# A change to a kernel

A Trainium2 kernel in raw Bass. Each change is traced through the code before it is run; then its result is given, and at the end why.

## The inputs

From the reference program:

~~~python
kernel_name = 'mk_xattn_ffn_d1_seqx_r8_7d802f'
~~~

The reference program's inputs, by name, type and shape:

~~~text
x: float32 [8, 56, 128]
ctx_768: float32 [8, 1500, 96]
L0_xattn_Wq: float32 [128, 512]
L0_xattn_Wk: float32 [96, 512]
L0_xattn_Wv: float32 [96, 512]
L0_xattn_Wout: float32 [512, 128]
L0_xattn_bout: float32 [128]
L0_ffn_clip_x: float32 [1]
L0_ffn_clip_down: float32 [1]
L0_ffn_w_gate: float32 [352, 128]
L0_ffn_w_up: float32 [352, 128]
L0_ffn_w_down: float32 [128, 352]
~~~

## The kernel

This version passes the check below. Parts that the changes do not touch are left out, as marked.

~~~python
import concourse.bass as bass
from concourse import mybir
from contextlib import ExitStack
F32 = mybir.dt.float32
F32R = mybir.dt.float32r
BF16 = mybir.dt.bfloat16
ACT = mybir.ActivationFunctionType
ALU = mybir.AluOpType
AX = mybir.AxisListType
B, S, D = 8, 56, 128
M, C = 1500, 96
H, DH = 8, 64
F = 352
KT = 125
T = M // KT
HQ = H * S
G = 4
GQ = HQ // G
MC = 500
NM = M // MC
CHUNKS = G * NM
PAIRS = B // 2
# ... lines 23 to 31 stand in the diff
SCALE = DH ** -0.5
EPS = 1e-5
QMAX = 127.0
# ... lines 35 to 40 stand in the diff
    with stack:
        def sb(name, shape, dt=F32):
            return stack.enter_context(nc.sbuf_tensor(name, shape, dt))
        def ps(name, cols=512, dt=F32):
            return stack.enter_context(nc.psum_tensor(name, [128, cols], dt))
        def sem(name):
            return stack.enter_context(nc.semaphore(name))
# ... lines 48 to 52 left out
        wvo = sb("wvo", [C, H, D])
        bout = sb("bout", [TOK, D])
        clips = sb("clips", [128, 2])
        sig127 = sb("sig127", [128, 2])
        x_in = sb("x_in", [TOK, PAIRS, D])
        xb = sb("xb", [TOK, PAIRS, D])
# ... lines 59 to 63 left out
        minus_half = sb("minus_half", [TOK, PAIRS])
        xn = sb("xn", [TOK, PAIRS, D])
        xnT = sb("xnT", [D, ALLTOK])
        x1_now = sb("x1_now", [TOK, D])
        x1 = sb("x1", [TOK, PAIRS, D])
# ... lines 69 to 83 stand in the diff
        e_hi = sb("e_hi", [KT, RING, HQ], F32R)
        e_lo = sb("e_lo", [KT, RING, HQ], F32R)
        den_t = sb("den_t", [32, HQ])
        inv_t = sb("inv_t", [C, HQ // 32])
# ... lines 88 to 118 left out
        p_s = [ps(f"p_s{i}") for i in range(2)]
        p_m = ps("p_m", NM * 512)
        p_o = [ps(f"p_o{i}") for i in range(2)]
        p_x = ps("p_x")
        p_mb = [p_m[:, 512 * i:512 * i + 512] for i in range(NM)]
        q_banks = [p_s[0], p_s[1], p_o[0], p_o[1]]
        g_banks = [p_s[0], p_s[1], p_x]
        u_banks = p_mb
        xh_banks = [p_o[0], p_s[1]]
        y_banks = [p_o[0], p_o[1]]
# ... lines 129 to 135 stand in the diff
            w_step w_step2 w_quantised wT_made wT_copied
            xhT_made x1T_made x1T_copied xmax3_step xmax_step xmax_spread xscale_made x_raised x_quantised
            gate_made up_made up2_made silu_made h_made last_h_made h_step hmax_ready hmax_spread hs_made
            h_step2 h_raised h_quantised y_made y_step out_stored""".split()
        sems = {n: sem(n) for n in names}
# ... lines 141 to 192 stand in the diff
        @block.gpsimd
        def _(pool):
            pool.memset(ident[:, :], 0.0).then_inc(s.ident_made, 1)
            pool.wait_ge(s.ident_made, 1)
            pool.memset(minus_half[:, :], -0.5).then_inc(s.consts_made, 1)
            pool.wait_ge(s.consts_made, 1)
            pool.affine_select(out=ident[:, :], in_=ident[:, :], compare_op=ALU.not_equal, fill=1.0,
                               base=0, pattern=[[-1, 128]], channel_multiplier=1).then_inc(s.ident_made, 1)
# ... lines 201 to 239 stand in the diff
            pool.wait_ge(s.up2_made, 1)
            for cols in HALVES:
                pool.tensor_tensor(hh[0:96, 2, cols], silu[0:96, 2, cols], up2[:, cols], ALU.mult)\
                    .then_inc(s.last_h_made, 1)
        @block.scalar
        def _(act):
# ... lines 246 to 253 left out
            for k in range(2):
                act.wait_ge(s.wqk_made, k + 1)
                act.activation(wqk[:, 4 * k:4 * k + 4, :],
                               p_mb[k][:, 0:4 * C].rearrange("p (h c) -> p h c", c=C), ACT.Copy)\
                    .then_inc(s.wqk_copied, 1)
                if k == 0:
                    act.wait_ge(s.xnT_made, 1)
# ... lines 261 to 268 stand in the diff
                act.activation(e_full[0:C, 0, g * GQ:(g + 1) * GQ], q_banks[g][0:C, 0:GQ], ACT.Copy)\
                    .then_inc(s.first_q_full_made, 1)
            act.wait_ge(s.bias_loaded, 48)
# ... lines 272 to 278 stand in the diff
                if h == H - DVE_HEADS - 1:
                    row_copy(0, slice(0, 3 * GQ))
# ... lines 281 to 324 stand in the diff
                if k < 2:
                    act.activation(dst, src[:, 0:F], ACT.Copy).then_inc(s.wT_copied, 1)
                else:
                    act.activation(dst[:, 0:2, :], src[:, 0:2 * D].rearrange("p (f n) -> p f n", n=D), ACT.Copy)
                    act.activation(dst[0:96, 2, :], src[0:96, 2 * D:3 * D], ACT.Copy).then_inc(s.wT_copied, 1)
            act.activation(warm[:, :], sig127[0:1, :], ACT.Silu)
            act.wait_ge(s.x1T_made, 1)
            act.activation(x1T[:, :], p_s[0][:, 0:ALLTOK], ACT.Copy).then_inc(s.x1T_copied, 1)
# ... lines 333 to 341 left out
            for f, (f0, fn) in enumerate(FT):
                act.wait_ge(s.gate_made, f + 1)
                act.activation(silu[0:fn, f, :], g_banks[f][0:fn, 0:ALLTOK], ACT.Silu,
                               scale=xscale[0:fn, f:f + 1]).then_inc(s.silu_made, 1)
# ... lines 346 to 354 left out
        def _(dve):
# ... lines 356 to 362 left out
            for p in range(PAIRS):
                last = dve.bn_stats(stats[:, p, :], x_in[:, p, :])
            last.then_inc(s.ln_step, 1)
            dve.wait_ge(s.ln_step, 1)
            for p in range(PAIRS):
                last = dve.bn_aggr(mv[:, p, :], stats[:, p, :])
            last.then_inc(s.ln_step, 1)
            dve.wait_ge(s.ln_step, 2)
            dve.tensor_scalar(veps[:, :], mv[:, :, 1], EPS, None, ALU.add).then_inc(s.ln_step, 1)
# ... lines 372 to 416 stand in the diff
                    dve.wait_ge(s.pv_done, T * b + T)
                    dve.transpose(den_t[:, :], p_o[par][C:128, 0:HQ]).then_inc(s.norm_step, 1)
                elif step == 1:
                    dve.wait_ge(s.norm_step, done + 1)
                    dve.reciprocal(inv_t[0:32, :], den_t[:, :].rearrange("p (k j) -> p k j", j=32)[:, :, 0])\
                        .then_inc(s.norm_step, 1)
                elif step == 2:
                    dve.wait_ge(s.norm_step, done + 2)
                    dve.tensor_copy(inv_t[32:64, :], inv_t[0:32, :]).then_inc(s.norm_step, 1)
                    dve.tensor_copy(inv_t[64:96, :], inv_t[0:32, :]).then_inc(s.norm_step, 1)
                elif step == 3:
                    dve.wait_ge(s.norm_step, done + 4)
                    dve.transpose(inv[:, :], inv_t[:, :].unsqueeze(2).to_broadcast([C, HQ // 32, 32]))\
                        .then_inc(s.norm_step, 1)
                else:
                    dve.wait_ge(s.norm_step, done + 5)
                    dve.tensor_tensor(attn[:, :, par, :], p_o[par][0:C, 0:HQ].rearrange("p (h i) -> p h i", i=S),
                                      inv[:, :].rearrange("p (h i) -> p h i", i=S), ALU.mult)\
                        .then_inc(s.attn_made, 1)
            def normalise_last():
                step = norm_half
# ... lines 438 to 454 left out
                def scale(k, cols, blocks, heads):
# ... lines 456 to 459 left out
                dve.wait_ge(s.pv_done, T * B)
# ... lines 461 to 469 left out
                scale(*halves[1])
            def residual(p, step, last=False):
# ... lines 472 to 478 stand in the diff
                    dve.bn_stats(stats2[:, :], x1_now[:, :]).then_inc(s.ln2_step, 1)
# ... lines 480 to 487 stand in the diff
                else:
                    dve.wait_ge(s.ln2_step, 5 * p + 2)
                    dve.tensor_scalar(veps2[:, :], mv2[:, 1:2], EPS, None, ALU.add).then_inc(s.veps2_made, 1)
            def layernorm2(p):
                dve.tensor_scalar(x1_now[:, :], x1_now[:, :], mv2[:, 0:1], None, ALU.subtract)\
                    .then_inc(s.x_centred, 1)
# ... lines 494 to 501 stand in the diff
                    dve.reduce_max(wmax[:, k:k + 2], w[:, 0:2, :], AX.X, apply_absolute_value=True)
                    dve.reduce_max(wmax[0:96, k + 2:k + 3], w[0:96, 2, :], AX.X, apply_absolute_value=True)
                dve.reduce_max(wmax[:, 6:7], wd[:, :], AX.X, apply_absolute_value=True).then_inc(s.w_step, 1)
                dve.wait_ge(s.w_step, 2)
                dve.tensor_scalar(wscale[:, :], wmax[:, :], 1.0 / QMAX, None, ALU.mult).then_inc(s.w_step, 1)
                dve.wait_ge(s.w_step, 3)
                dve.reciprocal(winv[:, :], wscale[:, :]).then_inc(s.w_step, 1)
# ... lines 509 to 512 left out
                for w, q, r, cols in jobs:
                    dve.tensor_scalar(wt1[0:w.shape[0], cols], w, r, ROUND, ALU.mult, ALU.add).then_inc(s.w_step, 1)
                for n, (w, q, r, cols) in enumerate(jobs):
                    fn = w.shape[0]
                    dve.wait_ge(s.w_step, 5 + n)
                    dve.tensor_scalar(wt2[0:fn, cols], wt1[0:fn, cols], ROUND, QMAX, ALU.subtract, ALU.min)\
                        .then_inc(s.w_step2, 1)
                for n, (w, q, r, cols) in enumerate(jobs):
# ... lines 521 to 532 stand in the diff
                    dve.wait_ge(s.clip_exp, 1)
# ... lines 534 to 558 stand in the diff
            normalise_last()
            for step in range(4):
                residual(PAIRS - 1, step, last=True)
            dve.wait_ge(s.ln2_step, 5 * PAIRS - 3)
            dve.tensor_scalar(x1_now[:, :], x1_now[:, :], mv2[:, 0:1], None, ALU.subtract).then_inc(s.xmax_step, 1)
            dve.wait_ge(s.xmax_step, 2)
            dve.reduce_max(xmax1[:, :], x1_now[:, :], AX.X, apply_absolute_value=True).then_inc(s.xmax_step, 1)
            dve.wait_ge(s.pow2_made, PAIRS)
            newton(dve, rstd2[:, :], nt2[:, :], veps2[:, :], s.ln2_step, 5 * (PAIRS - 1) + 2)
            dve.tensor_scalar(xmax[:, 3:4], xmax1[:, :], rstd2[:, :], -0.5, ALU.mult, ALU.mult).then_inc(s.xmax_step, 1)
            dve.tensor_scalar(xh[:, PAIRS - 1, :], x1_now[:, :], rstd2[:, :], -0.5, ALU.mult, ALU.mult)\
                .then_inc(s.xh_made, 1)
            dve.wait_ge(s.xmax_spread, 1)
            dve.reduce_max(xs[:, 0:1], p_mb[0][:, 0:2 * TOK], AX.X).then_inc(s.xmax_step, 1)
# ... lines 573 to 604 left out
            for k, cols in enumerate(HALVES):
                dve.wait_ge(s.last_h_made, k + 1)
                last = largest(2 + k, 2, cols)
# ... lines 608 to 639 left out
        def _(pe):
# ... lines 641 to 647 left out
            for h in range(H):
                last = pe.matmul(p_mb[h // 4][:, (h % 4) * C:(h % 4 + 1) * C], wqT[:, h, :], wkT[:, h, :],
                                 start=True, stop=True)
                if h % 4 == 3:
                    last.then_inc(s.wqk_made, 1)
                if h == 3:
# ... lines 654 to 706 stand in the diff
                last.then_inc(s.projected, 1)
            def project_last(p):
                for h in range(H):
                    pe.wait_ge(s.last_attn_made, 1 + h // 4)
                    last = pe.matmul(p_x[0:TOK, 0:D], attn[:, h, :, :].rearrange("c b i -> c (b i)"), wvo[:, h, :],
                                     start=(h == 0), stop=(h == H - 1))
                last.then_inc(s.projected, 1)
            def weights_vo(k):
                if k == 0:
                    pe.wait_ge(s.vo_loaded, 32)
                else:
                    pe.wait_ge(s.wvo_copied, k)
                for j in range(4):
                    last = pe.matmul(p_x[0:C, j * D:(j + 1) * D], wvT[:, 4 * k + j, :], wout[:, 4 * k + j, :],
                                     start=True, stop=True)
                last.then_inc(s.wvo_made, 1)
            def transpose_weights(k):
                o = p_mb[k].bitcast(BF16)
                for f, (f0, fn) in enumerate(FT):
                    if k < 2:
                        last = pe.transpose(o[:, f0:f0 + fn], (wg_q, wu_q)[k][0:fn, f, :], ident16[0:fn, 0:fn])
                    else:
                        last = pe.transpose(o[0:fn, f * D:(f + 1) * D], wd_q[:, f0:f0 + fn], ident16[:, :])
                last.then_inc(s.wT_made, 1)
# ... lines 731 to 742 left out
            for h in range(H):
                if h % 4 == 0:
                    pe.wait_ge(s.wqk_copied, h // 4 + 1)
                last = pe.matmul(q_banks[h // 2][0:C, (h % 2) * S:(h % 2 + 1) * S], wqk[:, h, :],
                                 xnT[:, 0:S], start=True, stop=True)
                if h % 2:
                    last.then_inc(s.first_q_made, 1)
            for p in range(1, PAIRS):
                pe.wait_ge(s.xn_made, p + 1)
                last = pe.transpose(p_x[:, p * TOK:(p + 1) * TOK], xn[:, p, :], ident[0:TOK, 0:TOK])
            last.then_inc(s.xnT_made, 1)
# ... lines 754 to 760 stand in the diff
                    if g == G - 1 and k == 1:
                        pe.wait_ge(s.max_made, G - 1)
                        for i in range(G - 1):
# ... lines 764 to 799 stand in the diff
                pe.transpose(xh_banks[p // 2][:, p * TOK:(p + 1) * TOK], xh[:, p, :], ident[0:TOK, 0:TOK])
                pe.transpose(p_s[0][:, p * TOK:(p + 1) * TOK], x1[:, p, :], ident[0:TOK, 0:TOK])
# ... lines 802 to 811 left out
            pe.wait_ge(s.xh_made, PAIRS)
# ... lines 813 to 830 left out
            for f, (f0, fn) in enumerate(FT):
                pe.wait_ge(s.h_quantised, f + 1)
                for k, cols in enumerate(HALVES):
                    last = pe.matmul(y_banks[k][:, 0:ALLTOK // 2], wdT[0:fn, f, :], hq[0:fn, f, cols],
                                     start=(f == 0), stop=(f == 2))
                    if f == 2:
                        last.then_inc(s.y_made, 1)
def newton(dve, r, t, v, step, n):
    dve.tensor_tensor(t, r, r, ALU.mult).then_inc(step, 1)
    dve.wait_ge(step, n + 1)
    dve.tensor_tensor(t, t, v, ALU.mult).then_inc(step, 1)
    dve.wait_ge(step, n + 2)
    dve.scalar_tensor_tensor(r, t, 3.0, r, ALU.subtract, ALU.mult).then_inc(step, 1)
    dve.wait_ge(step, n + 3)
def kernel(x, ctx_768, L0_xattn_Wq, L0_xattn_Wk, L0_xattn_Wv, L0_xattn_Wout, L0_xattn_bout,
# ... lines 846 to 849 left out
    a = {k: np.asarray(v) for k, v in locals().items() if k not in ("np", "bacc", "run_bass_kernel_spmd")}
    ctx = a["ctx_768"]
# ... lines 852 to 858 stand in the diff
        "wout_d": a["L0_xattn_Wout"].reshape(H, DH, D).transpose(1, 0, 2),
        "bout_d": np.broadcast_to(a["L0_xattn_bout"][None], (TOK, D)),
# ... lines 861 to 872 left out
~~~

## The check

Each version is built for the chip and then run in the instruction-level simulator with its race detector on. The run must end, and the outputs must be finite and agree with the reference within bounds. A version can fail by a data race, a semaphore race, a deadlock, NaN or inf, wrong values, a read of memory that it has not written, or a refusal by the build. The simulator fills memory that was never written with NaN and refuses most reads of bytes that still belong to an earlier tile.

## Change 1, to the kernel above

~~~diff
--- before.py
+++ after.py
@@ -23,9 +23,11 @@
 TOK = 2 * S
 ALLTOK = B * S
 LAG = 3
-CTX_STEPS = (4, 6, 7, 9)
-CHUNK_PLAN = (0, 2, 1, 2, 1, 2, 1, 2, 1)
-FIRST_CHUNK_PLAN = (0, 0, 2, 2, 1, 2, 2, 1, 2)
+NATIVE = (2, 5, 8, 11)
+SPLIT = tuple(t for t in range(T) if t not in NATIVE)
+NS, NN = len(SPLIT), len(NATIVE)
+HALF_S = NS // 2
+FIRST_CHUNK_PLAN = (0, 1, 1, 1, 1, 1, 1, 2, 2, 2)
 FIRST_QUERY_PLAN = (1, 2, 2, 3)
 DVE_HEADS = 2
 RING = 4
@@ -35,6 +37,16 @@
 ROUND = 1.5 * 2.0 ** 23
 HALVES = [slice(0, ALLTOK // 2), slice(ALLTOK // 2, ALLTOK)]
 FT = [(0, 128), (128, 128), (256, 96)]
+def chunks_at(b, t):
+    if t >= T - 2:
+        return [(b + 2, t - (T - 2))] if b + 2 < B else []
+    if b + 1 >= B:
+        return []
+    if b == 0:
+        return [(1, c) for c in range(sum(FIRST_CHUNK_PLAN[:t]), sum(FIRST_CHUNK_PLAN[:t + 1]))]
+    return [(b + 1, t + 2)]
+def splits_before(n):
+    return NS * (n // T) + sum(t < n % T for t in SPLIT)
 def program(nc, x_d, ctxT_d, ctx_d, wqT_d, wkT_d, wvT_d, wout_d, bout_d, clipx_d, clipd_d,
             wg_d, wu_d, wd_d, out_d):
     stack = ExitStack()
@@ -69,15 +81,15 @@
         xh = sb("xh", [TOK, PAIRS, D])
         stats2, mv2 = sb("stats2", [TOK, 6]), sb("mv2", [TOK, 2])
         veps2, rstd2, nt2 = sb("veps2", [TOK, 1]), sb("rstd2", [TOK, 1]), sb("nt2", [TOK, 1])
-        q_hi = sb("q_hi", [C, B, HQ], F32R)
+        q_hi = sb("q_hi", [C + 1, B, HQ], F32R)
         q_lo = sb("q_lo", [C, B, HQ], F32R)
-        q_now = [sb(f"q_now{p}", [C + 1, HQ], F32R) for p in range(2)]
         ctxT_in = [sb(f"ctxT_in{p}", [C, M]) for p in range(2)]
-        ctxT_hi = [sb(f"ctxT_hi{p}", [C + 1, M], F32R) for p in range(2)]
+        ctxT_hi = [sb(f"ctxT_hi{p}", [C + 1, M], F32R) for p in range(3)]
         ctxT_lo = [sb(f"ctxT_lo{p}", [C, M], F32R) for p in range(2)]
-        ctx_in = [sb(f"ctx_in{p}", [KT, T, C]) for p in range(2)]
-        ctx_hi = [sb(f"ctx_hi{p}", [KT, T, D], F32R) for p in range(2)]
-        ctx_lo = [sb(f"ctx_lo{p}", [KT, T, C], F32R) for p in range(2)]
+        ctx_in = [sb(f"ctx_in{p}", [KT, NS, C]) for p in range(2)]
+        ctx_hi = [sb(f"ctx_hi{p}", [KT, NS, D], F32R) for p in range(2)]
+        ctx_lo = [sb(f"ctx_lo{p}", [KT, NS, C], F32R) for p in range(2)]
+        ctx_nat = [sb(f"ctx_nat{p}", [KT, NN, D]) for p in range(2)]
         chunk_max = sb("chunk_max", [GQ, G, NM])
         maxima = [sb(f"maxima{p}", [GQ, G]) for p in range(2)]
         e_full = sb("e_full", [KT, RING, HQ])
@@ -129,7 +141,7 @@
         names = """
             x_loaded qk_loaded vo_loaded bias_loaded ffn_loaded filler_made warm_made ident_made consts_made ones_made
             ln_step pow_made xn_made xnT_made xnT_copied wqk_made wqk_copied wvo_made wvo_copied clip_exp clip_step
-            first_q_made q_copied first_q_full_made first_q_lo_made q_made q_hi_made q_full_made q_lo_made
+            first_q_made first_q_hi_made first_q_full_made first_ctxT_hi_made first_ctxT_lo_made first_ctx_hi_made first_q_lo_made q_made q_hi_made q_full_made q_lo_made
             last_q_lo_made row_made ctxT_hi_made ctxT_lo_made ctx_hi_made ctx_lo_made
             max_scored chunk_max_made max_made scored exp_made lo_made pv_done norm_step attn_made last_attn_made
             projected x1_made x1_kept ln2_step veps2_made pow2_made x_centred xh_made
@@ -141,52 +153,66 @@
         s = type("Sems", (), sems)
         ctxT_loaded = [sem(f"ctxT_loaded{p}") for p in range(2)]
         ctx_loaded = [sem(f"ctx_loaded{p}") for p in range(2)]
+        nat_loaded = [sem(f"nat_loaded{p}") for p in range(2)]
         norm_half = [sem(f"norm_half{k}") for k in range(2)]
         max_moved = [sem(f"max_moved{p}") for p in range(2)]
         block = stack.enter_context(nc.Block())
-        def batches(eng, batch):
-            batch(0, 0, 0, True, False)
-            with eng.Fori(1, PAIRS) as i:
-                batch(2 * i - 1, 1, i - 1, False, False)
-                batch(2 * i, 0, i, False, False)
-            batch(B - 1, 1, PAIRS - 1, False, True)
+        def key_piece(k):
+            return slice(k * MC, (k + 1) * MC)
+        def wait_ctxT_hi(eng, b, k):
+            if b < 2:
+                eng.wait_ge(s.first_ctxT_hi_made, b + 1)
+            else:
+                eng.wait_ge(s.ctxT_hi_made, NM * (b - 2) + k + 1)
+        def wait_ctxT_lo(eng, b):
+            if b == 0:
+                eng.wait_ge(s.first_ctxT_lo_made, 1)
+            else:
+                eng.wait_ge(s.ctxT_lo_made, NM * b)
         @block.sync
         def _(sp):
-            def load_ctx(b, par, half):
-                sp.dma_start(ctxT_in[par][:, :], ctxT_d[bass.ds(b, 1), :, :].rearrange("o c m -> (o c) m"))\
-                    .then_inc(ctxT_loaded[par], 16)
-                sp.dma_start(ctx_in[par][:, :, :].rearrange("k t c -> k (t c)"),
-                             ctx_d[bass.ds(b, 1), :, :].rearrange("o k n -> (o k) n"))\
-                    .then_inc(ctx_loaded[par], 16)
-            def move_max(b, par):
-                for g in range(G):
-                    sp.wait_ge(s.max_made, G * b + g + 1)
-                    sp.dma_start(q_now[par][C:C + 1, g * GQ:(g + 1) * GQ].bitcast(F32),
-                                 maxima[par][:, g:g + 1]).then_inc(max_moved[par], 16)
+            def load_ctxT(b):
+                sp.dma_start(ctxT_in[b % 2][:, :], ctxT_d[b, :, :]).then_inc(ctxT_loaded[b % 2], 16)
+            def load_ctx(b):
+                sp.dma_start(ctx_in[b % 2][:, :, :].rearrange("k t c -> k (t c)"), ctx_d[b, :, 0:NS * C])\
+                    .then_inc(ctx_loaded[b % 2], 16)
+            def load_nat(b):
+                sp.dma_start(ctx_nat[b % 2][:, :, 0:C],
+                             ctx_d[b, :, NS * C:T * C].rearrange("k (t c) -> k t c", c=C)).then_inc(nat_loaded[b % 2], 16)
+            def move_max(b, g):
+                sp.wait_ge(s.max_made, G * b + g + 1)
+                sp.dma_start(q_hi[C:C + 1, b, g * GQ:(g + 1) * GQ].bitcast(F32),
+                             maxima[b % 2][:, g:g + 1]).then_inc(max_moved[b % 2], 16)
             sp.dma_start(x_in[:, :, :], x_d).then_inc(s.x_loaded, 16)
             sp.dma_start(wqT[:, :, :], wqT_d).then_inc(s.qk_loaded, 16)
-            load_ctx(0, 0, 0)
+            load_ctxT(0)
             sp.wait_ge(s.qk_loaded, 32)
-            load_ctx(1, 1, 0)
+            load_ctxT(1)
+            load_ctx(0)
+            load_nat(0)
+            load_ctx(1)
+            load_nat(1)
             sp.dma_start(wg[:, 0:2, :], wg_d[0:256, :].rearrange("(t p) h -> p t h", p=128)).then_inc(s.ffn_loaded, 16)
             sp.dma_start(wg[0:96, 2, :], wg_d[256:F, :]).then_inc(s.ffn_loaded, 16)
             sp.dma_start(wu[:, 0:2, :], wu_d[0:256, :].rearrange("(t p) h -> p t h", p=128)).then_inc(s.ffn_loaded, 16)
             sp.dma_start(wu[0:96, 2, :], wu_d[256:F, :]).then_inc(s.ffn_loaded, 16)
             sp.dma_start(wd[:, :], wd_d).then_inc(s.ffn_loaded, 16)
-            def load_second_next(b, par, half):
-                sp.wait_ge(s.ctxT_lo_made, b + 1)
-                sp.wait_ge(s.ctx_lo_made, b + 1)
-                load_ctx(b + 2, par, half)
-            load_second_next(0, 0, 0)
-            move_max(1, 1)
-            with sp.Fori(1, PAIRS - 1) as i:
-                load_second_next(2 * i - 1, 1, i)
-                move_max(2 * i, 0)
-                load_second_next(2 * i, 0, i)
-                move_max(2 * i + 1, 1)
-            load_second_next(B - 3, 1, 0)
-            move_max(B - 2, 0)
-            move_max(B - 1, 1)
+            wait_ctxT_lo(sp, 0)
+            load_ctxT(2)
+            sp.wait_ge(s.ctx_lo_made, 2)
+            load_ctx(2)
+            for b in range(B - 1):
+                move_max(b + 1, 0)
+                if b:
+                    sp.wait_ge(s.pv_done, T * b)
+                    load_nat(b + 1)
+                for g in range(1, G):
+                    move_max(b + 1, g)
+                if b + 3 < B:
+                    wait_ctxT_lo(sp, b + 1)
+                    load_ctxT(b + 3)
+                    sp.wait_ge(s.ctx_lo_made, 2 * (b + 2))
+                    load_ctx(b + 3)
             sp.wait_ge(s.y_step, 2)
             sp.dma_start(out_d[:, HALVES[0]], y[:, HALVES[0]]).then_inc(s.out_stored, 16)
             sp.wait_ge(s.out_stored, 32)
@@ -201,39 +227,45 @@
             pool.wait_ge(s.ident_made, 2)
             pool.tensor_copy(ident16[:, :], ident[:, :]).then_inc(s.ident_made, 1)
             pool.wait_ge(s.ident_made, 3)
-            def ones(p):
-                pool.memset(ctxT_hi[p][C:C + 1, :].bitcast(F32), -1.0).then_inc(s.ones_made, 1)
-                pool.wait_ge(s.ones_made, 2 * p + 1)
-                pool.memset(ctx_hi[p][:, :, C:D].bitcast(F32), 1.0).then_inc(s.ones_made, 1)
-                pool.wait_ge(s.ones_made, 2 * p + 2)
-            ones(0)
+            pool.memset(ctxT_hi[0][C:C + 1, :].bitcast(F32), -1.0).then_inc(s.ones_made, 1)
+            pool.wait_ge(s.ones_made, 1)
+            pool.memset(ctx_hi[0][:, :, C:D].bitcast(F32), 1.0).then_inc(s.ones_made, 1)
+            pool.wait_ge(s.ones_made, 2)
+            pool.memset(ctx_nat[0][:, :, C:D], 1.0).then_inc(s.ones_made, 1)
+            pool.wait_ge(s.ones_made, 3)
             pool.wait_ge(s.ln_step, 3)
             pool.tensor_tensor(rstd[:, :], veps[:, :], minus_half[:, :], ALU.pow).then_inc(s.pow_made, 1)
             pool.wait_ge(s.pow_made, 1)
-            ones(1)
-            pool.wait_ge(s.ctxT_hi_made, 1)
+            pool.memset(ctxT_hi[1][C:C + 1, :].bitcast(F32), -1.0).then_inc(s.ones_made, 1)
+            pool.wait_ge(s.ones_made, 4)
+            pool.memset(ctx_hi[1][:, :, C:D].bitcast(F32), 1.0).then_inc(s.ones_made, 1)
+            pool.wait_ge(s.ones_made, 5)
+            pool.memset(ctx_nat[1][:, :, C:D], 1.0).then_inc(s.ones_made, 1)
+            pool.wait_ge(s.ones_made, 6)
+            pool.memset(ctxT_hi[2][C:C + 1, :].bitcast(F32), -1.0).then_inc(s.ones_made, 1)
+            pool.wait_ge(s.ones_made, 7)
+            wait_ctxT_hi(pool, 0, 0)
             pool.tensor_tensor(ctxT_lo[0][:, :], ctxT_in[0][:, :], ctxT_hi[0][0:C, :], ALU.subtract)\
-                .then_inc(s.ctxT_lo_made, 1)
+                .then_inc(s.first_ctxT_lo_made, 1)
             pool.wait_ge(s.first_q_full_made, G)
-            pool.tensor_tensor(q_lo[:, 0, :], e_full[0:C, 0, :], q_now[0][0:C, :], ALU.subtract)\
+            pool.tensor_tensor(q_lo[:, 0, :], e_full[0:C, 0, :], q_hi[0:C, 0, :], ALU.subtract)\
                 .then_inc(s.first_q_lo_made, 1)
             for h in range(H - DVE_HEADS):
                 pool.wait_ge(s.q_full_made, h + 1)
                 pool.tensor_tensor(q_lo[:, 1:B, h * S:(h + 1) * S],
                                    q_full[h].rearrange("p (b i) -> p b i", i=S),
-                                   q_hi[:, 1:B, h * S:(h + 1) * S], ALU.subtract).then_inc(s.q_lo_made, 1)
-            def batch(b, par, half, first, last):
-                for t in range(T):
-                    n = T * b + t
-                    k = t % RING
+                                   q_hi[0:C, 1:B, h * S:(h + 1) * S], ALU.subtract).then_inc(s.q_lo_made, 1)
+            for n in range(T * B):
+                b, t = divmod(n, T)
+                if t in SPLIT:
+                    k = n % RING
                     pool.wait_ge(s.exp_made, 2 * n + 2)
                     pool.tensor_tensor(e_lo[:, k, :], e_full[:, k, :], e_hi[:, k, :], ALU.subtract)\
                         .then_inc(s.lo_made, 1)
-                    if not first and not last and par == 0 and t == 8:
-                        pool.wait_ge(s.veps2_made, half)
-                        pool.tensor_tensor(rstd2[:, :], veps2[:, :], minus_half[:, 0:1], ALU.pow)\
-                            .then_inc(s.pow2_made, 1)
-            batches(pool, batch)
+                if b % 2 and b >= 3 and t == 1:
+                    pool.wait_ge(s.veps2_made, (b - 1) // 2)
+                    pool.tensor_tensor(rstd2[:, :], veps2[:, :], minus_half[:, 0:1], ALU.pow)\
+                        .then_inc(s.pow2_made, 1)
             pool.wait_ge(s.veps2_made, PAIRS)
             pool.tensor_tensor(rstd2[:, :], veps2[:, :], minus_half[:, 0:1], ALU.pow).then_inc(s.pow2_made, 1)
             pool.wait_ge(s.silu_made, 3)
@@ -261,8 +293,8 @@
                     act.activation(xnT[:, 0:TOK], p_mb[2][:, 0:TOK], ACT.Copy, scale=-0.5).then_inc(s.xnT_copied, 1)
             for g in range(G):
                 act.wait_ge(s.first_q_made, g + 1)
-                act.activation(q_now[0][0:C, g * GQ:(g + 1) * GQ], q_banks[g][0:C, 0:GQ], ACT.Copy)\
-                    .then_inc(s.q_copied, 1)
+                act.activation(q_hi[0:C, 0, g * GQ:(g + 1) * GQ], q_banks[g][0:C, 0:GQ], ACT.Copy)\
+                    .then_inc(s.first_q_hi_made, 1)
             act.wait_ge(s.xnT_made, 2)
             act.activation(xnT[:, TOK:ALLTOK], p_x[:, TOK:ALLTOK], ACT.Copy, scale=-0.5).then_inc(s.xnT_copied, 1)
             for g in range(G):
@@ -272,7 +304,7 @@
             act.activation(sig127[:, :], clips[:, :], ACT.Exp, scale=-1.0).then_inc(s.clip_exp, 1)
             def row_copy(k, cols):
                 act.wait_ge(s.row_made, k + 1)
-                act.activation(q_now[0][C:C + 1, cols], p_x[C:C + 1, cols], ACT.Copy)\
+                act.activation(q_hi[C:C + 1, 0, cols], p_x[C:C + 1, cols], ACT.Copy)\
                     .then_inc(max_moved[0], 8 * G)
             for h in range(H):
                 q_psum = q_banks[h % 4][0:C, S:ALLTOK]
@@ -281,44 +313,49 @@
                 if h == H - DVE_HEADS:
                     row_copy(1, slice(3 * GQ, HQ))
                 act.wait_ge(s.q_made, h + 1)
-                act.activation(q_hi[:, 1:B, h * S:(h + 1) * S], q_psum.rearrange("p (b i) -> p b i", i=S), ACT.Copy)\
+                act.activation(q_hi[0:C, 1:B, h * S:(h + 1) * S], q_psum.rearrange("p (b i) -> p b i", i=S), ACT.Copy)\
                     .then_inc(s.q_hi_made, 1)
                 if h < H - DVE_HEADS:
                     act.activation(q_full[h], q_psum, ACT.Copy).then_inc(s.q_full_made, 1)
-            act.wait_ge(s.q_hi_made, H)
-            def copy_q(b, par):
-                act.activation(q_now[par][0:C, :], q_hi[:, bass.ds(b, 1), :].rearrange("c o n -> c (o n)"),
-                               ACT.Copy).then_inc(s.q_copied, 1)
-            def split_ctx_hi(b, par, half, part):
-                if part == 0:
-                    act.wait_ge(ctx_loaded[par], 16 * half + 16)
-                tiles = slice(part * 3, part * 3 + 3)
-                act.activation(ctx_hi[par][:, tiles, 0:C], ctx_in[par][:, tiles, :], ACT.Copy)\
+            def split_ctxT_hi(b, k):
+                if k == 0:
+                    act.wait_ge(ctxT_loaded[b % 2], 16 * (b // 2 + 1))
+                    if b >= 3:
+                        act.wait_ge(s.scored, T * (b - 2))
+                act.activation(ctxT_hi[b % 3][0:C, key_piece(k)], ctxT_in[b % 2][:, key_piece(k)], ACT.Copy)\
+                    .then_inc(s.ctxT_hi_made, 1)
+            def split_ctx_hi(b, k):
+                if k == 0:
+                    act.wait_ge(ctx_loaded[b % 2], 16 * (b // 2 + 1))
+                    if b >= 2:
+                        act.wait_ge(s.pv_done, T * (b - 1))
+                tiles = slice(k * HALF_S, (k + 1) * HALF_S)
+                act.activation(ctx_hi[b % 2][:, tiles, 0:C], ctx_in[b % 2][:, tiles, :], ACT.Copy)\
                     .then_inc(s.ctx_hi_made, 1)
-            def batch(b, par, half, first, last):
-                if not last and not first:
-                    copy_q(b + 1, 1 - par)
-                for t in range(T):
-                    n = T * b + t
-                    k = t % RING
-                    if first and t == 1:
-                        copy_q(b + 1, 1 - par)
-                    if first and t in (2, 6):
-                        part = t // 4
-                        act.wait_ge(s.wvo_made, part + 1)
-                        act.activation(wvo[:, 4 * part:4 * part + 4, :],
-                                       p_x[0:C, 0:4 * D].rearrange("p (h c) -> p h c", c=D), ACT.Copy)\
-                            .then_inc(s.wvo_copied, 1)
-                    if not last and t in CTX_STEPS:
-                        split_ctx_hi(b + 1, 1 - par, half + par, CTX_STEPS.index(t))
-                    act.wait_ge(s.scored, n + 1)
-                    if not (first and t < RING):
-                        act.wait_ge(s.pv_done, n - RING + 1)
-                    act.activation(e_hi[:, k, :], p_s[t % 2][0:KT, 0:HQ], ACT.Exp, scale=SCALE)\
+            for n in range(T * B):
+                b, t = divmod(n, T)
+                k = n % RING
+                if b == 0 and t in (2, 6):
+                    part = t // 4
+                    act.wait_ge(s.wvo_made, part + 1)
+                    act.activation(wvo[:, 4 * part:4 * part + 4, :],
+                                   p_x[0:C, 0:4 * D].rearrange("p (h c) -> p h c", c=D), ACT.Copy)\
+                        .then_inc(s.wvo_copied, 1)
+                act.wait_ge(s.scored, n + 1)
+                if n >= RING:
+                    act.wait_ge(s.pv_done, n - RING + 1)
+                if t in SPLIT:
+                    act.activation(e_hi[:, k, :], p_s[n % 2][0:KT, 0:HQ], ACT.Exp, scale=SCALE)\
                         .then_inc(s.exp_made, 1)
-                    act.activation(e_full[:, k, :], p_s[t % 2][0:KT, 0:HQ], ACT.Exp, scale=SCALE)\
+                    act.activation(e_full[:, k, :], p_s[n % 2][0:KT, 0:HQ], ACT.Exp, scale=SCALE)\
                         .then_inc(s.exp_made, 1)
-            batches(act, batch)
+                else:
+                    act.activation(e_full[:, k, :], p_s[n % 2][0:KT, 0:HQ], ACT.Exp, scale=SCALE)\
+                        .then_inc(s.exp_made, 2)
+                if t in (3, 6) and b + 1 < B:
+                    split_ctx_hi(b + 1, t // 3 - 1)
+                if t in (5, 8, 11) and b + 2 < B:
+                    split_ctxT_hi(b + 2, t // 3 - 1)
             for k, dst in enumerate((wgT[:, :], wuT[:, :], wdT[:, :, :])):
                 src = p_mb[k].bitcast(BF16)
                 act.wait_ge(s.wT_made, k + 1)
@@ -372,45 +409,50 @@
             dve.wait_ge(s.ln_step, 3)
             dve.wait_ge(s.pow_made, 1)
             newton(dve, rstd[:, :], nt[:, :], veps[:, :], s.ln_step, 3)
-            def split_ctxT_hi(b, par, half, first=False):
-                dve.wait_ge(ctxT_loaded[par], 16 * half + 16)
-                if not first:
-                    dve.wait_ge(s.scored, T * (b - 1))
-                dve.tensor_copy(ctxT_hi[par][0:C, :], ctxT_in[par][:, :]).then_inc(s.ctxT_hi_made, 1)
             for p in range(PAIRS):
-                if p == 1:
-                    split_ctxT_hi(0, 0, 0, True)
                 dve.tensor_scalar(xn[:, p, :], x_in[:, p, :], mv[:, p, 0:1], rstd[:, p:p + 1],
                                   ALU.subtract, ALU.mult).then_inc(s.xn_made, 1)
-            def split_ctxT_lo(b, par):
-                dve.wait_ge(s.ctxT_hi_made, b + 1)
-                dve.tensor_tensor(ctxT_lo[par][:, :], ctxT_in[par][:, :], ctxT_hi[par][0:C, :], ALU.subtract)\
-                    .then_inc(s.ctxT_lo_made, 1)
-            def split_ctx_lo(b, par):
-                dve.wait_ge(s.ctx_hi_made, 4 * (b + 1))
-                dve.tensor_tensor(ctx_lo[par][:, :, :], ctx_in[par][:, :, :], ctx_hi[par][:, :, 0:C],
+            def first_ctxT_hi(b):
+                dve.wait_ge(ctxT_loaded[b], 16)
+                dve.tensor_copy(ctxT_hi[b][0:C, :], ctxT_in[b][:, :]).then_inc(s.first_ctxT_hi_made, 1)
+            first_ctxT_hi(0)
+            def split_ctxT_lo(b, k):
+                wait_ctxT_hi(dve, b, k)
+                if k == 0 and b >= 2:
+                    dve.wait_ge(s.scored, T * (b - 1))
+                dve.tensor_tensor(ctxT_lo[b % 2][:, key_piece(k)], ctxT_in[b % 2][:, key_piece(k)],
+                                  ctxT_hi[b % 3][0:C, key_piece(k)], ALU.subtract).then_inc(s.ctxT_lo_made, 1)
+            def split_ctx_lo(b, k):
+                if b == 0:
+                    dve.wait_ge(s.first_ctx_hi_made, 1)
+                else:
+                    dve.wait_ge(s.ctx_hi_made, 2 * (b - 1) + k + 1)
+                if k == 0 and b >= 2:
+                    dve.wait_ge(s.pv_done, T * (b - 1))
+                tiles = slice(k * HALF_S, (k + 1) * HALF_S)
+                dve.tensor_tensor(ctx_lo[b % 2][:, tiles, :], ctx_in[b % 2][:, tiles, :], ctx_hi[b % 2][:, tiles, 0:C],
                                   ALU.subtract).then_inc(s.ctx_lo_made, 1)
             def chunk(b, c):
                 dve.wait_ge(s.max_scored, CHUNKS * b + c + 1)
                 dve.reduce_max(chunk_max[:, c // NM, c % NM:c % NM + 1], p_mb[c % NM][0:GQ, 0:MC], AX.X)\
                     .then_inc(s.chunk_max_made, 1)
-            def group(b, par, g):
+            def group(b, g):
                 dve.wait_ge(s.chunk_max_made, CHUNKS * b + NM * g + NM)
-                dve.reduce_max(maxima[par][:, g:g + 1], chunk_max[:, g, :], AX.X).then_inc(s.max_made, 1)
+                dve.reduce_max(maxima[b % 2][:, g:g + 1], chunk_max[:, g, :], AX.X).then_inc(s.max_made, 1)
             for c in range(CHUNKS):
                 chunk(0, c)
                 if c >= NM and c % NM == 0:
-                    group(0, 0, c // NM - 1)
-            group(0, 0, G - 1)
-            split_ctxT_hi(1, 1, 0, True)
+                    group(0, c // NM - 1)
+            group(0, G - 1)
+            first_ctxT_hi(1)
             dve.wait_ge(ctx_loaded[0], 16)
-            dve.tensor_copy(ctx_hi[0][:, :, 0:C], ctx_in[0][:, :, :]).then_inc(s.ctx_hi_made, 4)
+            dve.tensor_copy(ctx_hi[0][:, :, 0:C], ctx_in[0][:, :, :]).then_inc(s.first_ctx_hi_made, 1)
             for h in range(H - DVE_HEADS, H):
                 dve.wait_ge(s.q_hi_made, h + 1)
                 heads_q = slice(h * S, (h + 1) * S)
                 dve.tensor_tensor(q_lo[:, 1:B, heads_q],
                                   q_banks[h % 4][0:C, S:ALLTOK].rearrange("p (b i) -> p b i", i=S),
-                                  q_hi[:, 1:B, heads_q], ALU.subtract).then_inc(s.last_q_lo_made, 1)
+                                  q_hi[0:C, 1:B, heads_q], ALU.subtract).then_inc(s.last_q_lo_made, 1)
             def normalise(b, par, step):
                 done = 5 * b
                 if step == 0:
@@ -472,7 +514,7 @@
                 if step == 0:
                     dve.wait_ge(s.projected, p + 1)
                     dve.tensor_tensor(x1_now[:, :], p_x[0:TOK, 0:D],
-                                      xb[:, bass.ds(p, 1), :].rearrange("t o n -> t (o n)"), ALU.add)\
+                                      xb[:, p, :], ALU.add)\
                         .then_inc(s.x1_made, 1)
                 elif step == 1:
                     dve.wait_ge(s.x1_made, p + 1)
@@ -480,8 +522,7 @@
                 elif step == 2:
                     dve.wait_ge(s.ln2_step, 5 * p + 1)
                     if not last:
-                        dve.tensor_scalar(x1[:, bass.ds(p, 1), :].rearrange("t o n -> t (o n)"), x1_now[:, :],
-                                          1.0, None, ALU.mult).then_inc(s.x1_kept, 1)
+                        dve.tensor_scalar(x1[:, p, :], x1_now[:, :], 1.0, None, ALU.mult).then_inc(s.x1_kept, 1)
                     dve.bn_aggr(mv2[:, :], stats2[:, :]).then_inc(s.ln2_step, 1)
                     if last:
                         dve.tensor_copy(x1[:, PAIRS - 1, :], x1_now[:, :]).then_inc(s.x1_kept, 1)
@@ -494,8 +535,7 @@
                 dve.wait_ge(s.pow2_made, p + 1)
                 newton(dve, rstd2[:, :], nt2[:, :], veps2[:, :], s.ln2_step, 5 * p + 2)
                 dve.wait_ge(s.x_centred, p + 1)
-                dve.tensor_scalar(xh[:, bass.ds(p, 1), :].rearrange("t o n -> t (o n)"), x1_now[:, :],
-                                  rstd2[:, :], -0.5, ALU.mult, ALU.mult).then_inc(s.xh_made, 1)
+                dve.tensor_scalar(xh[:, p, :], x1_now[:, :], rstd2[:, :], -0.5, ALU.mult, ALU.mult).then_inc(s.xh_made, 1)
             def quantise_weights():
                 dve.wait_ge(s.ffn_loaded, 80)
                 for k, w in ((0, wg), (3, wu)):
@@ -521,12 +561,10 @@
                     dve.wait_ge(s.w_step2, 1 + n)
                     dve.tensor_scalar(q, wt2[0:w.shape[0], cols], -QMAX - 1, None, ALU.max)\
                         .then_inc(s.w_quantised, 1)
-            def batch(b, par, half, first, last):
-                nxt, nhalf = b + 1, half + par
-                if not last and not first:
-                    split_ctxT_hi(nxt, 1 - par, nhalf)
-                split_ctx_lo(b, par)
-                if first:
+            for b in range(B):
+                if b == 0:
+                    split_ctx_lo(0, 0)
+                    split_ctx_lo(0, 1)
                     dve.wait_ge(s.bias_loaded, 48)
                     dve.tensor_tensor(xb[:, :, :], x_in[:, :, :],
                                       bout[:, :].unsqueeze(1).to_broadcast([TOK, PAIRS, D]), ALU.add)
@@ -534,25 +572,27 @@
                     dve.tensor_scalar(sig127[:, :], sig127[:, :], 1.0, QMAX, ALU.add, ALU.mult)\
                         .then_inc(s.clip_step, 1)
                     dve.wait_ge(s.clip_step, 1)
-                    dve.reciprocal(sig127[:, :], sig127[:, :]).then_inc(s.attn_made, 1)
-                if last:
-                    for step in range(5):
-                        normalise(b - 1, 1 - par, step)
+                    dve.reciprocal(sig127[:, :], sig127[:, :])
+                for t in range(T):
+                    at = chunks_at(b, t)
+                    for nb, c in at:
+                        chunk(nb, c)
+                    if t <= 2 and b + 1 < B:
+                        split_ctxT_lo(b + 1, t)
+                    if 3 <= t <= 7 and b:
+                        normalise(b - 1, (b - 1) % 2, t - 3)
+                    if t in (5, 7) and b + 1 < B:
+                        split_ctx_lo(b + 1, (t - 5) // 2)
+                    if b % 2 == 0 and b and t >= T - 3:
+                        for step in ((0,), (1,), (2, 3))[t - (T - 3)]:
+                            residual((b - 2) // 2, step)
+                    if b % 2 and b >= 3 and t == 8:
+                        layernorm2((b - 3) // 2)
+                    for nb, c in at:
+                        if c % NM == NM - 1:
+                            group(nb, c // NM)
+                if b == B - 1:
                     quantise_weights()
-                    return
-                for c in range(CHUNKS):
-                    chunk(nxt, c)
-                    if not first and 2 <= c <= 6:
-                        normalise(b - 1, 1 - par, c - 2)
-                    if not first and par == 0 and 8 <= c:
-                        residual(half - 1, c - 8)
-                    if c >= NM and c % NM == 0:
-                        group(nxt, 1 - par, c // NM - 1)
-                group(nxt, 1 - par, G - 1)
-                split_ctxT_lo(nxt, 1 - par)
-                if not first and par == 0:
-                    layernorm2(half - 1)
-            batches(dve, batch)
             dve.reduce_max(xmax[:, 0:3], xh[:, 0:3, :], AX.X, apply_absolute_value=True).then_inc(s.xmax3_step, 1)
             dve.wait_ge(s.xmax3_step, 1)
             dve.reduce_max(xmax[:, 2:3], xmax[:, 0:3], AX.X).then_inc(s.xmax_step, 1)
@@ -654,53 +694,62 @@
                     pe.wait_ge(s.ident_made, 2)
                     pe.wait_ge(s.xn_made, 1)
                     pe.transpose(p_mb[2][:, 0:TOK], xn[:, 0, :], ident[0:TOK, 0:TOK]).then_inc(s.xnT_made, 1)
-            def max_chunk(b, par, c, first=False):
+            def max_chunk(b, c, first=False):
                 g, k = c // NM, c % NM
-                if c == 0:
-                    pe.wait_ge(s.ctxT_hi_made, b + 1)
-                if first or c == 0:
-                    pe.wait_ge(s.q_copied, g + 1 if first else b + G)
-                if not (first and c < NM):
+                if g == 0:
+                    wait_ctxT_hi(pe, b, k)
+                if first:
+                    pe.wait_ge(s.first_q_hi_made, g + 1)
+                elif b == 1:
+                    pe.wait_ge(s.q_hi_made, H)
+                if CHUNKS * b + c >= NM:
                     pe.wait_ge(s.chunk_max_made, CHUNKS * b + c - NM + 1)
-                pe.matmul(p_mb[k][0:GQ, 0:MC], q_now[par][0:C, g * GQ:(g + 1) * GQ],
-                          ctxT_hi[par][0:C, k * MC:(k + 1) * MC], start=True, stop=True).then_inc(s.max_scored, 1)
-            def scores(b, par, half, t, first):
-                n = T * b + t
+                pe.matmul(p_mb[k][0:GQ, 0:MC], q_hi[0:C, b, g * GQ:(g + 1) * GQ],
+                          ctxT_hi[b % 3][0:C, key_piece(k)], start=True, stop=True).then_inc(s.max_scored, 1)
+            def scores(n):
+                b, t = divmod(n, T)
                 if t == 0:
-                    pe.wait_ge(s.ctxT_lo_made, b + 1)
-                    if first:
+                    wait_ctxT_lo(pe, b)
+                    if b == 0:
                         pe.wait_ge(s.first_q_lo_made, 1)
-                    else:
-                        pe.wait_ge(max_moved[par], 16 * G * (half + 1))
-                if not (first and t < 2):
+                if n >= 2:
                     pe.wait_ge(s.exp_made, 2 * (n - 1))
                 keys = slice(t * KT, (t + 1) * KT)
-                o = p_s[t % 2][0:KT, 0:HQ]
-                pe.matmul(o, ctxT_lo[par][:, keys], q_now[par][0:C, :], start=True, stop=False)
-                pe.matmul(o, ctxT_hi[par][0:C, keys], q_lo[:, bass.ds(b, 1), :].rearrange("c o n -> c (o n)"),
-                          start=False, stop=False)
-                if first and t == 0:
-                    pe.wait_ge(max_moved[0], 16 * G)
-                pe.matmul(o, ctxT_hi[par][:, keys], q_now[par][:, :], start=False, stop=True).then_inc(s.scored, 1)
-            def weighted(b, par, t, early=False):
-                n = T * b + t
-                k = t % RING
+                o = p_s[n % 2][0:KT, 0:HQ]
+                pe.matmul(o, ctxT_lo[b % 2][:, keys], q_hi[0:C, b, :], start=True, stop=False)
+                pe.matmul(o, ctxT_hi[b % 3][0:C, keys], q_lo[:, b, :], start=False, stop=False)
                 if t == 0:
-                    pe.wait_ge(s.ctx_lo_made, b + 1)
-                    if early:
+                    pe.wait_ge(max_moved[b % 2], 16 * G * (b // 2 + 1))
+                pe.matmul(o, ctxT_hi[b % 3][:, keys], q_hi[:, b, :], start=False, stop=True).then_inc(s.scored, 1)
+            def weighted(n):
+                b, t = divmod(n, T)
+                k, o = n % RING, p_o[b % 2]
+                if t == 0:
+                    if b < 2:
                         pe.wait_ge(s.last_q_lo_made, DVE_HEADS)
                     else:
-                        pe.wait_ge(s.attn_made, b)
+                        pe.wait_ge(s.attn_made, b - 1)
+                if t in NATIVE:
+                    j = NATIVE.index(t)
+                    if j == 0:
+                        pe.wait_ge(nat_loaded[b % 2], 16 * (b // 2 + 1))
+                    pe.wait_ge(s.exp_made, 2 * n + 2)
+                    pe.matmul(o[:, 0:HQ], ctx_nat[b % 2][:, j, :], e_full[:, k, :], start=(t == 0), stop=(t == T - 1),
+                              skip_group_check=True).then_inc(s.pv_done, 1)
+                    return
+                j = SPLIT.index(t)
+                if j % HALF_S == 0:
+                    pe.wait_ge(s.ctx_lo_made, 2 * b + j // HALF_S + 1)
                 pe.wait_ge(s.exp_made, 2 * n + 1)
-                pe.matmul(p_o[par][:, 0:HQ], ctx_hi[par][:, t, :], e_hi[:, k, :], start=(t == 0), stop=False,
+                pe.matmul(o[:, 0:HQ], ctx_hi[b % 2][:, j, :], e_hi[:, k, :], start=(t == 0), stop=False,
                           skip_group_check=True)
-                pe.matmul(p_o[par][0:C, 0:HQ], ctx_lo[par][:, t, :], e_hi[:, k, :], start=False, stop=False,
+                pe.matmul(o[0:C, 0:HQ], ctx_lo[b % 2][:, j, :], e_hi[:, k, :], start=False, stop=False,
                           skip_group_check=True)
-                pe.wait_ge(s.lo_made, n + 1)
-                pe.matmul(p_o[par][:, 0:HQ], ctx_hi[par][:, t, :], e_lo[:, k, :], start=False, stop=(t == T - 1),
+                pe.wait_ge(s.lo_made, splits_before(n) + 1)
+                pe.matmul(o[:, 0:HQ], ctx_hi[b % 2][:, j, :], e_lo[:, k, :], start=False, stop=(t == T - 1),
                           skip_group_check=True).then_inc(s.pv_done, 1)
             def project(p):
-                pe.wait_ge(s.attn_made, 2 * p + 3)
+                pe.wait_ge(s.attn_made, 2 * p + 2)
                 for h in range(H):
                     last = pe.matmul(p_x[0:TOK, 0:D], attn[:, h, :, :].rearrange("c b i -> c (b i)"), wvo[:, h, :],
                                      start=(h == 0), stop=(h == H - 1))
@@ -754,7 +803,7 @@
             heads = iter(range(H))
             for g, n_heads in enumerate(FIRST_QUERY_PLAN):
                 for k in range(NM):
-                    max_chunk(0, 0, NM * g + k, first=True)
+                    max_chunk(0, NM * g + k, first=True)
                 if g == 0:
                     pe.wait_ge(s.xnT_copied, 2)
                 for k in range(n_heads):
@@ -764,36 +813,28 @@
                             last = row(i)
                         last.then_inc(s.row_made, 1)
                     query(next(heads))
-            pe.wait_ge(s.ones_made, 2)
+            pe.wait_ge(s.ones_made, 7)
             pe.wait_ge(max_moved[0], 8 * G)
             pe.wait_ge(s.max_made, G)
             row(G - 1).then_inc(s.row_made, 1)
-            def batch(b, par, half, first, last):
-                for t in range(T):
-                    scores(b, par, half, t, first)
-                    plan = FIRST_CHUNK_PLAN if first else CHUNK_PLAN
-                    if not last:
-                        for c in range(sum(plan[:t]), sum(plan[:t + 1])):
-                            max_chunk(b + 1, 1 - par, c)
-                    if not first and par == 0 and t == 6:
-                        project(half - 1)
-                    if first and t in (1, 5):
-                        weights_vo(t // 4)
-                    if t >= LAG:
-                        weighted(b, par, t - LAG, early=first)
-                    elif not first:
-                        weighted(b - 1, 1 - par, T - LAG + t)
-            batch(0, 0, 0, True, False)
-            pe.wait_ge(s.q_lo_made, H - DVE_HEADS)
-            pe.wait_ge(s.ones_made, 4)
-            with pe.Fori(1, PAIRS) as i:
-                batch(2 * i - 1, 1, i - 1, False, False)
-                batch(2 * i, 0, i, False, False)
-            batch(B - 1, 1, PAIRS - 1, False, True)
+            for n in range(T * B):
+                b, t = divmod(n, T)
+                if n == T:
+                    pe.wait_ge(s.q_lo_made, H - DVE_HEADS)
+                scores(n)
+                for nb, c in chunks_at(b, t):
+                    max_chunk(nb, c)
+                if b % 2 == 0 and b and t == 8:
+                    project((b - 2) // 2)
+                if b == 0 and t in (1, 5):
+                    weights_vo(t // 4)
+                if n >= LAG:
+                    weighted(n - LAG)
+            for n in range(T * B - LAG, T * B):
+                weighted(n)
             pe.wait_ge(s.w_quantised, 7)
-            for t in range(T - LAG, T):
-                transpose_weights(t - (T - LAG))
-                weighted(B - 1, 1, t)
+            for k in range(3):
+                transpose_weights(k)
             pe.wait_ge(s.xh_made, PAIRS - 1)
             pe.wait_ge(s.x1_kept, PAIRS - 1)
             for p in range(PAIRS - 1):
@@ -852,7 +893,7 @@
     arrays = {
         "x_in_d": a["x"].reshape(PAIRS, TOK, D).transpose(1, 0, 2),
         "ctxT_d": ctx.transpose(0, 2, 1),
-        "ctx_d": ctx.reshape(B, T, KT, C).transpose(0, 2, 1, 3).reshape(B, KT, T * C),
+        "ctx_d": ctx.reshape(B, T, KT, C)[:, SPLIT + NATIVE].transpose(0, 2, 1, 3).reshape(B, KT, T * C),
         "wqT_d": a["L0_xattn_Wq"].reshape(D, H, DH).transpose(2, 1, 0),
         "wkT_d": a["L0_xattn_Wk"].reshape(C, H, DH).transpose(2, 1, 0),
         "wvT_d": a["L0_xattn_Wv"].reshape(C, H, DH).transpose(2, 1, 0),
~~~

### Trace

1. The diff in order.
- Constants: NATIVE=(2,5,8,11), SPLIT=(0,1,3,4,6,7,9,10), NS=8, HALF_S=4, a ten-entry first plan, `chunks_at`, `splits_before`.
- Buffers: q_now goes, q_hi gains row 96, ctxT_hi becomes three buffers, ctx_in/hi/lo hold 8 tiles, ctx_nat is added.
- Semaphores: first_* names and nat_loaded added, q_copied dropped; wait helpers added.
- SP: loads and move_max unrolled. Pool: seven ones steps, lo only for SPLIT, pow at t=1.
- ACT: q_hi directly, ctxT_hi from batch 2, native exp with inc 2.
- DVE: piecewise lo splits, new positions for normalise, residual, layernorm2 and quantise; the sig127 reciprocal loses its increment.
- PE: rewritten chunks, scores, weighted. Host: ctx_d tiles reordered.

2. Space and shapes. q_now frees 2*1792=3584 bytes, the third ctxT_hi adds 6000. ctx_in/hi/lo were 2*(4608+6144+4608)=30720; now 2*(3072+4096+3072)=20480 plus ctx_nat 2*2048=4096. The net is -3728 bytes. On the host `[:, SPLIT + NATIVE]` picks 12 tiles: split in 0:768, native in 768:1152, matching the two DMA slices.

3. Chunk plan. The first plan sums to 0+6+6=12, with chunks 6,7 at t=7, 8,9 at t=8, 10,11 at t=9. For b≥1, t=0..9 gives chunks 2..11, and t=10,11 of the batch before gave 0,1. PE and DVE both use `chunks_at`, so the global order agrees. Wait `CHUNKS * b + c - NM + 1` for (2,0) is 22, meaning chunk (1,9) has left bank 0. Group closes occur at c=2,5,8,11, each found even in the two-chunk trips.

4. Can the three-deep ctxT_hi be overwritten early? Batch 3 goes to buffer 0 at ACT (1,5), after `act.wait_ge(s.scored, T * (b - 2))` = 12, so all batch 0 scores are done; chunks and lo splits of batch 0 precede those scores. Batch 7 overwrites batch 4 after scored 60. The count `NM * (b - 2) + k + 1` gives 1,2,3 for batch 2 and 16..18 for batch 7. Every read is covered.

5. ctxT_lo and ctxT_in. Batch 1's three pieces raise ctxT_lo_made to 3 = NM*1. DVE waits scored T*(b-1) before overwriting the buffer used by b-2. SP reloads ctxT_in for b+3 after all lo pieces of b+1, and lo follows hi, so both readers are finished. ACT's 16*(b//2+1) is 32 for batches 2 and 3. Closed.

6. ctx buffers. The first copy gives first_ctx_hi_made 1; batch 1 waits ctx_hi_made 1 and 2, batch 7 waits 13 and 14, and ACT makes 14. ctx_lo_made is 2 per batch, and weighted waits 2b+1 at j=0 and 2b+2 at j=4. Overwrite of hi or lo waits pv_done T*(b-1), the end of batch b-2. SP waits ctx_lo_made 2 before load 2 and 4 before load 3.

7. Native tiles. Who writes ctx_nat before its first read? Columns 0:96 come from DMA (nat_loaded 16), columns 96:128 from Pool memsets, and PE waits ones_made 7. load_nat(2) waits pv_done 12, past the last read of buffer 0 by batch 0. The PE operands are both F32 in SBUF, K=125, M=128, N=448 in one bank; t=0 is split with start=True and t=11 native with stop. The Trainium skill states that the first matmul's flag clears the bank's written bits and later ones accumulate; only t=0 carries start.

8. Exp ring. Split makes 1+1, native makes 2, so tile n ends at 2n+2. scores(n) waits 2(n-1), which covers exp n-2 out of p_s[n%2]. ACT overwrites slot n%4 after pv_done n-3, thus tile n-4 is consumed, including e_full read by PE. Pool waits 2n+2 before e_lo. lo_made: n=3 waits splits_before(3)+1=3, as tiles 0,1,3 make three; n=94 (b=7,t=10) waits 56+7+1=64, the total.

9. q_hi and max_moved. Chunk (1,0) waits q_hi_made 8. Batch 0's row comes from ACT, 32+32=64 = 16*G*1. Batch 1 waits 64 on parity 1, batch 2 waits 128 on parity 0, batch 7 waits 256 on parity 1; four groups times 16 each agree. Row 96 is disjoint from the chunk operand 0:C. maxima of batch 2 are written at DVE (1,0), after PE has gone past scores(0) and the rows. For b≥1 q_lo: q_lo_made 6 at n=12, last_q_lo_made 2 at n=3.

10. Could the initial p_s bank still be read? PE waits max_moved[0] 32, incremented by row_copy(0) after head 4's copies, before scores(0); the second 32 follows head 5's copies and precedes scores(1). p_o[0] and p_o[1] wait last_q_lo_made 2, which covers heads 6 and 7.

11. attn_made no longer receives the sig127 increment, so it equals the normalised batches. weighted(b,0) waits b-1, meaning batch b-2 left p_o[b%2]. project(p) waits 2p+2, both halves. normalise(2p+2) rewrites attn half 0 only after pv_done of that batch, whose last matmul follows project in PE order; the skill says matmuls complete in order. sig127 is read by ACT after wT_made, which depends on w_quantised issued later by DVE; VectorE's queue is strict FIFO and the distance includes many waits on its own semaphores.

12. Residual path: project at t=8 for b=2,4,6, residual steps at 9,10,11, Pool pow at (b+1,1) with veps2_made 1,2,3, layernorm2 at (b+1,8). ln2_step gives 5p+1, 5p+2, then three from newton to 5p+5. The final batch yields 17 = 5*PAIRS-3. x1_now is rewritten only after layernorm2.

13. Deadlock walk, middle batch b=4. PE t=0: chunk (5,2) needs ctxT_hi piece 2 from ACT (3,11), after exp 47, whose pv_done 44 was served at PE n=46. DVE t=3 waits pv_done 48, served at PE t=2; that needs no later DVE chunk. PE t=5 needs nat 4, issued in SP loop 3 after pv_done 36. DVE t=7 needs ACT (4,6) for ctx_hi; ACT needs PE up to t=6. DVE t=9 needs PE project at t=8, which needs DVE t=7. SP between: move_max(5,0) from DVE t=0, then pv_done 48, then groups at t=3,6,9, then ctxT_lo and ctx_lo_made 12 from t=7. No backward edge appears. First batch: weights_vo at 1 and 5 precedes ACT copies at 2 and 6.

14. The tail: quantise after b=7's loop, PE waits w_quantised 7 after all weighted, so p_mb is free. xh_made 3 comes after normalise(6), freeing p_o[0]. The aliases behind q_full, wt1 and any left-out use of q_copied are not printed; the verdict does not rest on them.

15. Forecast: no fault met on the printed lines. The riskiest new access is the ctxT_hi[b % 3] overwrite from ACT, closed by `act.wait_ge(s.scored, T * (b - 2))`. The version should pass, with left-out aliases as the remaining doubt.

Verdict before the run: it passes the check (chance of passing: 80 in 100).

### Result

The version passed the check. It also gave the right result on a Trainium2 chip.

## Why change 1 passed

A near version failed with a semaphore race:

~~~text
SemaphoreRace: Activation (I-418) increments semaphore 133:ctx_hi_made from 2 to 3 and is not ordered after DVE (I-917)'s wait for it >= 1, which can be met by DVE (I-911) (incremented it to 2) and also by this update: on hardware the wait may pass after either.
~~~

From that version to this one (the hunks that bear on the fault; 4 others are left out):

~~~diff
--- before.py
+++ after.py
@@ -142,5 +142,5 @@
             x_loaded qk_loaded vo_loaded bias_loaded ffn_loaded filler_made warm_made ident_made consts_made ones_made
             ln_step pow_made xn_made xnT_made xnT_copied wqk_made wqk_copied wvo_made wvo_copied clip_exp clip_step
-            first_q_made first_q_hi_made first_q_full_made first_q_lo_made q_made q_hi_made q_full_made q_lo_made
+            first_q_made first_q_hi_made first_q_full_made first_ctxT_hi_made first_ctxT_lo_made first_ctx_hi_made first_q_lo_made q_made q_hi_made q_full_made q_lo_made
             last_q_lo_made row_made ctxT_hi_made ctxT_lo_made ctx_hi_made ctx_lo_made
             max_scored chunk_max_made max_made scored exp_made lo_made pv_done norm_step attn_made last_attn_made
@@ -160,4 +160,14 @@
         def key_piece(k):
             return slice(k * MC, (k + 1) * MC)
+        def wait_ctxT_hi(eng, b, k):
+            if b < 2:
+                eng.wait_ge(s.first_ctxT_hi_made, b + 1)
+            else:
+                eng.wait_ge(s.ctxT_hi_made, NM * (b - 2) + k + 1)
+        def wait_ctxT_lo(eng, b):
+            if b == 0:
+                eng.wait_ge(s.first_ctxT_lo_made, 1)
+            else:
+                eng.wait_ge(s.ctxT_lo_made, NM * b)
         @block.sync
         def _(sp):
@@ -235,7 +245,7 @@
             pool.memset(ctxT_hi[2][C:C + 1, :].bitcast(F32), -1.0).then_inc(s.ones_made, 1)
             pool.wait_ge(s.ones_made, 7)
-            pool.wait_ge(s.ctxT_hi_made, NM)
+            wait_ctxT_hi(pool, 0, 0)
             pool.tensor_tensor(ctxT_lo[0][:, :], ctxT_in[0][:, :], ctxT_hi[0][0:C, :], ALU.subtract)\
-                .then_inc(s.ctxT_lo_made, NM)
+                .then_inc(s.first_ctxT_lo_made, 1)
             pool.wait_ge(s.first_q_full_made, G)
             pool.tensor_tensor(q_lo[:, 0, :], e_full[0:C, 0, :], q_hi[0:C, 0, :], ALU.subtract)\
@@ -405,8 +415,8 @@
             def first_ctxT_hi(b):
                 dve.wait_ge(ctxT_loaded[b], 16)
-                dve.tensor_copy(ctxT_hi[b][0:C, :], ctxT_in[b][:, :]).then_inc(s.ctxT_hi_made, NM)
+                dve.tensor_copy(ctxT_hi[b][0:C, :], ctxT_in[b][:, :]).then_inc(s.first_ctxT_hi_made, 1)
             first_ctxT_hi(0)
             def split_ctxT_lo(b, k):
-                dve.wait_ge(s.ctxT_hi_made, NM * b + k + 1)
+                wait_ctxT_hi(dve, b, k)
                 if k == 0 and b >= 2:
                     dve.wait_ge(s.scored, T * (b - 1))
@@ -414,5 +424,8 @@
                                   ctxT_hi[b % 3][0:C, key_piece(k)], ALU.subtract).then_inc(s.ctxT_lo_made, 1)
             def split_ctx_lo(b, k):
-                dve.wait_ge(s.ctx_hi_made, 2 * b + k + 1)
+                if b == 0:
+                    dve.wait_ge(s.first_ctx_hi_made, 1)
+                else:
+                    dve.wait_ge(s.ctx_hi_made, 2 * (b - 1) + k + 1)
                 if k == 0 and b >= 2:
                     dve.wait_ge(s.pv_done, T * (b - 1))
@@ -434,5 +447,5 @@
             first_ctxT_hi(1)
             dve.wait_ge(ctx_loaded[0], 16)
-            dve.tensor_copy(ctx_hi[0][:, :, 0:C], ctx_in[0][:, :, :]).then_inc(s.ctx_hi_made, 2)
+            dve.tensor_copy(ctx_hi[0][:, :, 0:C], ctx_in[0][:, :, :]).then_inc(s.first_ctx_hi_made, 1)
             for h in range(H - DVE_HEADS, H):
                 dve.wait_ge(s.q_hi_made, h + 1)
~~~

The place where the near version broke was a handover: the first split of `ctx_hi` comes from DVE, the later ones from ACT. `ctxT_hi` has the same handover, and `ctxT_lo` has one from Pool to DVE.

In the near version DVE's whole-tensor copy did `.then_inc(s.ctx_hi_made, 2)`, and ACT's `split_ctx_hi(1, 0)` added 1 to the same semaphore. DVE's `split_ctx_lo(0, 0)` waited for >= 1. The message names DVE I-917 as the wait, DVE I-911 as the update to 2 and Activation I-418 as the one from 2 to 3.

ACT reaches that split after exp tile 3, having waited on `scored` 4 and `ctx_loaded[1]`. Neither follows DVE's wait or the update by I-911 that it counts. `pv_done` first holds ACT at n = 4, and its first count needs `ctx_lo_made`. So ACT's increment could also meet the wait. The rule, taken from the message, is that a wait must not be meetable by an update that is ordered neither after it nor after the updates it counts.

This version gives the DVE copy `first_ctx_hi_made`, waited for with `dve.wait_ge(s.first_ctx_hi_made, 1)`. `ctx_hi_made` then belongs to ACT alone, and waits run from 1 to 14. `first_ctxT_hi_made` and `first_ctxT_lo_made` likewise part DVE from ACT and Pool from DVE; whether those two would also have been reported is not run.

The trace in hindsight. The forecast was right. Step 6 came nearest: it counted `first_ctx_hi_made` 1 and `ctx_hi_made` 1 to 14 correctly. It tested counts and buffer reuse, though, and never asked which engines increment one semaphore, the risk the near version shows. Step 9 counted `max_moved[0]` as 32+32 from ACT, then 128 with SP's DMAs, without testing the order between the two. The result settles the doubt of steps 14 and 15 about aliases in left-out lines, as far as the check and the reported chip run reach.

To carry over. When a first batch is produced by one engine and later batches by another, list every incrementer of each shared semaphore and check that the later engine's first increment is ordered after every wait meant for the first, or after the increments that wait counts; correct totals do not show this.
